# Sparse expert stage reworked: fp32 row gather and fp32 transposes, up-projection with the weights stationary so the hidden tile needs no transpose, shorter slot pipeline

A Trainium2 kernel in raw Bass, reviewed for correctness before it was run.

## The reference

~~~python
import numpy as np
import jax
import jax.numpy as jnp
def _softmax(x, axis=-1):
    return jax.nn.softmax(x, axis=axis)
def _gelu(x):
    return jax.nn.gelu(x, approximate=True)
def _silu(x):
    return jax.nn.silu(x)
def _sigmoid(x):
    return jax.nn.sigmoid(x)
def _layernorm(x, axis=-1, eps=1e-05):
    m = jnp.mean(x, axis=axis, keepdims=True)
    v = jnp.var(x, axis=axis, keepdims=True)
    return (x - m) / jnp.sqrt(v + eps)
def _scatter_add(tgt, idx, src, axis=0):
    return tgt.at[idx].add(src)
def _segment_sum(src, seg, n):
    return jax.ops.segment_sum(src, seg, n)
kernel_name = 'mk_xattn_ffn_d1_seqx_r4_575066'
def setup_inputs(seed: int=0):
    np.random.seed(seed)
    _w = jnp.asarray
    def _rec_inputs():
        import jax
        import jax.numpy as jnp
        _rk = jax.random.key(seed)
        x = 7.22e-05 + 1 * jax.random.normal(jax.random.fold_in(_rk, 1), (4, 1024, 256), jnp.float32)
        _lenS = 1024 - jax.random.randint(jax.random.fold_in(_rk, 7), (4,), 0, max(1, 1024 // 4) + 1, jnp.int32)
        _lenS2 = 64 - jax.random.randint(jax.random.fold_in(_rk, 8), (4,), 0, max(1, 64 // 4) + 1, jnp.int32)
        _ctx_768P = jax.random.normal(jax.random.fold_in(_rk, 11), (4, 16, 192), jnp.float32)
        _ctx_768c = jax.random.dirichlet(jax.random.fold_in(_rk, 511), 0.3 * jnp.ones((16,), jnp.float32), (4, 64))
        _ctx_768t = jnp.einsum('bsk,bkd->bsd', _ctx_768c, _ctx_768P)
        _ctx_768t = _ctx_768t * jax.lax.rsqrt(jnp.mean(jnp.square(_ctx_768t)) + 1e-12) * 0.953939
        ctx_768 = -0.000191848 + 0.999787 * (_ctx_768t + 0.3 * jax.random.normal(jax.random.fold_in(_rk, 611), (4, 64, 192), jnp.float32))
        return (x, ctx_768)
    x, ctx_768 = _rec_inputs()
    def _L0_xattn_setup():
        import jax, jax.numpy as jnp
        import numpy as np
        NUM_HEADS = 16
        CLAMP = 10000.0
        key = jax.random.key(seed)
        ks = jax.random.split(key, 8)
        B, Nq, Nkv, Cq, Ckv = (4, 512, 512, 256, 192)
        s_q = 1.0 / np.sqrt(Cq)
        s_kv = 1.0 / np.sqrt(Ckv)
        return {'query': jax.random.normal(ks[0], (B, Nq, Cq), jnp.float32), 'key_value': jax.random.normal(ks[1], (B, Nkv, Ckv), jnp.float32), 'Wq': jax.random.normal(ks[2], (Cq, Cq), jnp.float32) * s_q, 'bq': jnp.zeros((Cq,), jnp.float32), 'Wk': jax.random.normal(ks[3], (Ckv, Cq), jnp.float32) * s_kv, 'bk': jnp.zeros((Cq,), jnp.float32), 'Wv': jax.random.normal(ks[4], (Ckv, Cq), jnp.float32) * s_kv, 'bv': jnp.zeros((Cq,), jnp.float32), 'Wo': jax.random.normal(ks[5], (Cq, Cq), jnp.float32) * s_q, 'bo': jnp.zeros((Cq,), jnp.float32)}
    _L0_xattn_all = _L0_xattn_setup()
    _L0_xattn_in = {k: v for k, v in _L0_xattn_all.items() if k in ('Wq', 'bq', 'Wk', 'bk', 'Wv', 'bv', 'Wo', 'bo')}
    del _L0_xattn_all
    def _L0_ffn_setup():
        import jax, jax.numpy as jnp
        import numpy as np
        E = 8
        TOP_K = 2
        SCALE = 1.0
        def _swiglu(x, wg, wu, wd):
            gate = jax.nn.silu(x @ wg.T)
            up = x @ wu.T
            return gate * up @ wd.T
        key = jax.random.key(seed)
        ks = jax.random.split(key, 8)
        B, L, D, H = (2, 512, 256, 512)
        s = 0.02
        return {'x': jax.random.normal(ks[0], (B, L, D), jnp.float32), 'gate_w': jax.random.normal(ks[1], (E, D), jnp.float32) * s, 'sh_gate': jax.random.normal(ks[2], (H, D), jnp.float32) * s, 'sh_up': jax.random.normal(ks[3], (H, D), jnp.float32) * s, 'sh_down': jax.random.normal(ks[4], (D, H), jnp.float32) * s, 'eg': jax.random.normal(ks[5], (E, H, D), jnp.float32) * s, 'eu': jax.random.normal(ks[6], (E, H, D), jnp.float32) * s, 'ed': jax.random.normal(ks[7], (E, D, H), jnp.float32) * s}
    _L0_ffn_all = _L0_ffn_setup()
    _L0_ffn_in = {k: v for k, v in _L0_ffn_all.items() if k in ('gate_w', 'sh_gate', 'sh_up', 'sh_down', 'eg', 'eu', 'ed')}
    del _L0_ffn_all
    return {'x': x, 'ctx_768': ctx_768, 'L0_xattn_Wq': _L0_xattn_in['Wq'], 'L0_xattn_bq': _L0_xattn_in['bq'], 'L0_xattn_Wk': _L0_xattn_in['Wk'], 'L0_xattn_bk': _L0_xattn_in['bk'], 'L0_xattn_Wv': _L0_xattn_in['Wv'], 'L0_xattn_bv': _L0_xattn_in['bv'], 'L0_xattn_Wo': _L0_xattn_in['Wo'], 'L0_xattn_bo': _L0_xattn_in['bo'], 'L0_ffn_gate_w': _L0_ffn_in['gate_w'], 'L0_ffn_sh_gate': _L0_ffn_in['sh_gate'], 'L0_ffn_sh_up': _L0_ffn_in['sh_up'], 'L0_ffn_sh_down': _L0_ffn_in['sh_down'], 'L0_ffn_eg': _L0_ffn_in['eg'], 'L0_ffn_eu': _L0_ffn_in['eu'], 'L0_ffn_ed': _L0_ffn_in['ed']}
def reference(x, ctx_768, L0_xattn_Wq, L0_xattn_bq, L0_xattn_Wk, L0_xattn_bk, L0_xattn_Wv, L0_xattn_bv, L0_xattn_Wo, L0_xattn_bo, L0_ffn_gate_w, L0_ffn_sh_gate, L0_ffn_sh_up, L0_ffn_sh_down, L0_ffn_eg, L0_ffn_eu, L0_ffn_ed):
    import jax
    import jax.numpy as jnp
    def _L0_xattn_ref(query, key_value, Wq, bq, Wk, bk, Wv, bv, Wo, bo):
        import jax, jax.numpy as jnp
        import numpy as np
        NUM_HEADS = 16
        CLAMP = 10000.0
        B, Nq, Cq = query.shape
        Nkv = key_value.shape[1]
        H = NUM_HEADS
        D = Cq // H
        scale = D ** (-0.5)
        q = (query @ Wq + bq).reshape(B, Nq, H, D).transpose(0, 2, 1, 3)
        k = (key_value @ Wk + bk).reshape(B, Nkv, H, D).transpose(0, 2, 1, 3)
        v = (key_value @ Wv + bv).reshape(B, Nkv, H, D).transpose(0, 2, 1, 3)
        attn = jnp.einsum('bhqd,bhkd->bhqk', q, k) * scale
        attn = jnp.clip(attn, -CLAMP, CLAMP)
        attn = jax.nn.softmax(attn, axis=-1)
        attn = jnp.where(jnp.any(jnp.isnan(attn)), jnp.asarray(1.0 / Nkv, attn.dtype), attn)
        x = jnp.einsum('bhqk,bhkd->bqhd', attn, v).reshape(B, Nq, Cq)
        return x @ Wo + bo
    def _L0_ffn_ref(x, gate_w, sh_gate, sh_up, sh_down, eg, eu, ed):
        import jax, jax.numpy as jnp
        import numpy as np
        E = 8
        TOP_K = 2
        SCALE = 1.0
        def _swiglu(x, wg, wu, wd):
            gate = jax.nn.silu(x @ wg.T)
            up = x @ wu.T
            return gate * up @ wd.T
        B, L, D = x.shape
        T = B * L
        xf = x.reshape(T, D)
        shared = _swiglu(xf, sh_gate, sh_up, sh_down)
        router_logits = xf @ gate_w.T
        router_probs = jax.nn.softmax(router_logits.astype(jnp.float32), axis=-1)
        w, idx = jax.lax.top_k(router_probs, TOP_K)
        w = w / jnp.sum(w, axis=-1, keepdims=True)
        w = w.astype(x.dtype)
        comb = jnp.zeros((T, E), dtype=x.dtype).at[jnp.arange(T)[:, None], idx].add(w)
        g = jax.nn.silu(jnp.einsum('td,ehd->teh', xf, eg))
        u = jnp.einsum('td,ehd->teh', xf, eu)
        eo = jnp.einsum('teh,edh->ted', g * u, ed)
        routed = jnp.einsum('ted,te->td', eo, comb)
        out = shared + SCALE * routed
        return out.reshape(B, L, D)
    x = x + _L0_xattn_ref(_layernorm(x, axis=-1), ctx_768, L0_xattn_Wq, L0_xattn_bq, L0_xattn_Wk, L0_xattn_bk, L0_xattn_Wv, L0_xattn_bv, L0_xattn_Wo, L0_xattn_bo)
    x = x + _L0_ffn_ref(_layernorm(x, axis=-1), L0_ffn_gate_w, L0_ffn_sh_gate, L0_ffn_sh_up, L0_ffn_sh_down, L0_ffn_eg, L0_ffn_eu, L0_ffn_ed)
    return x
_drawn_inputs = setup_inputs
def setup_inputs(seed=0):
    import zlib
    import numpy as np
    out = dict(_drawn_inputs(seed))
    spreads = {'L0_xattn_bq': (0.0, 0.34),
     'L0_xattn_bk': (0.0, 0.8),
     'L0_xattn_bv': (0.0, 0.1),
     'L0_xattn_bo': (0.0, 0.1)}
    factors = {'L0_ffn_gate_w': 4.356,
     'L0_ffn_sh_gate': 2.757,
     'L0_ffn_sh_up': 2.734,
     'L0_ffn_sh_down': 2.733,
     'L0_ffn_eg': 3.819,
     'L0_ffn_eu': 3.755,
     'L0_ffn_ed': 3.764}
    for name, (base, spread) in spreads.items():
        noise = np.random.default_rng([zlib.crc32(name.encode()), seed]).standard_normal(out[name].shape)
        drawn = base * np.exp(spread * noise) if base else spread * noise
        out[name] = jnp.asarray(drawn.astype(out[name].dtype))
    for name, factor in factors.items():
        out[name] = (out[name] * factor).astype(out[name].dtype)
    return out
~~~

## The kernel before

This version passed the check below.

Parts that the change does not touch are left out, as marked.

~~~python
from contextlib import ExitStack
import concourse.bass as bass
from concourse import mybir
ALU = mybir.AluOpType
ACT = mybir.ActivationFunctionType
AX = mybir.AxisListType
F32 = mybir.dt.float32
F16 = mybir.dt.float16
I32 = mybir.dt.int32
P = 128
RSQRT_LINKS = 12
MAGIC = 1597463007.0
def build(nc, x, ctx_t, wq, bq, wk, bk, wv, bv, wo, bo, gate_t, w_all, out):
    B, N, C = x.shape
    CK, BK = ctx_t.shape
    KV = BK // B
    E = w_all.shape[0] // 3 - 1
    HD = 16
    D = C // HD
    HF = C // P
    HH = HD // HF
    F = w_all.shape[2] // HF
    FC = F // P
    T = B * N
    NT = T // P
    GT = 4
    GC = GT * P
    NG = NT // GT
    UT = 2
    UC = UT * P
    NU = NT // UT
    UB = NU // B
    JP = 4
    CLIP = 10000.0 * D ** 0.5
    SCALE = D ** -0.5
    EPS = 1e-5
    TOP = 2
    NS = (TOP * NT + E - 1 + 7) // 8 * 8
    NGB = 6
    OW = 2 * D + 2
    x_tiles = x.rearrange("b n c -> (b n) c").rearrange("(t p) c -> p t c", p=P)
    out_tiles = out.rearrange("b n c -> (b n) c").rearrange("(t p) c -> p t c", p=P)
    with ExitStack() as ctx:
        def sb(name, shape, dt):
            return ctx.enter_context(nc.sbuf_tensor(name, shape, dt))
        def sem(name):
            return ctx.enter_context(nc.semaphore(name))
        bank = [ctx.enter_context(nc.psum_tensor(f"bank{i}", [P, 512], F32)) for i in range(8)]
# ... lines 49 to 51 left out
        arena = sb("arena", [P, E * 3 * 2 * 1024], F16)
        w_rt = arena[:, :].rearrange("p (e m s n) -> p e m s n", e=E, m=3, s=2)
        w_qs = arena[:, :].rearrange("p (q s n) -> p q s n", q=3 * E, s=2)
        w_stage = sb("w_stage", [P, 4, 1024], F32)
        logits = sb("logits", [P, NT, E], F32)
        tri = sb("tri", [P, P], F16)
        ones_h = sb("ones_h", [P, P], F16)
        tile_step = sb("tile_step", [P, NT], F32)
        slot_no = sb("slot_no", [P, NS], F32)
        slot_row = sb("slot_row", [P, NT, TOP, 4], I32)
        pos_i = sb("pos_i", [P, TOP, NT], I32)
        slot_e = sb("slot_e", [P, NS], I32)
        map_sb = sb("map_sb", [P, 8, 4], I32)
        stage_w = w_stage[:, :, :].rearrange("p a n -> p (a n)")
        xg = stage_w[:, 0:1024].bitcast(F16).rearrange("p (r n) -> p r n", r=4)
        xgt = stage_w[:, 1024:1536].bitcast(F16).rearrange("p (r s h t) -> p r s h t", r=2, s=2, h=HF)
        ht = stage_w[:, 1536:2560].bitcast(F16).rearrange("p (r s f t) -> p r s f t", r=2, s=2, f=FC)
        y_sb = stage_w[:, 2560:3584].rearrange("p (r c) -> p r c", r=4)
        yd = arena[:, 0:4 * 2 * GT * C].bitcast(F32).rearrange("p (r k t c) -> p r k t c", r=2, k=TOP, t=GT)
        rows_d = nc.dram_tensor("rows_d", (T, 2 * C), F16, kind="Internal").ap()
        map_d = nc.dram_tensor("map_d", (NS * P, 4), I32, kind="Internal").ap()
        y_d = nc.dram_tensor("y_d", (TOP * T + NS * P, C), F32, kind="Internal").ap()
        ident = sb("ident", [P, P], F16)
        gate_hl = sb("gate_hl", [P, 2, HF, E], F16)
        gate_f = sb("gate_f", [P, HF, E], F32)
        used = [0]
        def carve(shape, dt, parts=P):
            n = 1
            for s in shape:
                n *= s
            cols = n * (2 if dt in (F32, I32) else 1)
            a = arena[0:parts, used[0]:used[0] + cols]
            used[0] += (cols + 15) // 16 * 16
# ... lines 85 to 245 left out
        pad_stored = sem("pad_stored")
        x2_stored = [sem("x2_stored0"), sem("x2_stored1")]
        pick_ready = sem("pick_ready")
        count_ready = sem("count_ready")
        place_ready = sem("place_ready")
        map_stored = sem("map_stored")
        map_loaded = [sem(f"map_loaded{i}") for i in range(8)]
        x_got = [sem(f"x_got{i}") for i in range(4)]
        y_out = [sem(f"y_out{i}") for i in range(4)]
        sp_xt = sem("sp_xt")
        sp_xt_copied = sem("sp_xt_copied")
        sp_up = sem("sp_up")
        sp_silu = sem("sp_silu")
        sp_h = sem("sp_h")
        sp_hh = sem("sp_hh")
        sp_hl = sem("sp_hl")
        sp_ht = sem("sp_ht")
        sp_ht_copied = sem("sp_ht_copied")
        sp_down = sem("sp_down")
        sp_y = sem("sp_y")
        yd_loaded = [sem("yd_loaded0"), sem("yd_loaded1")]
        yd_link = sem("yd_link")
        fin_ready = sem("fin_ready")
        block = ctx.enter_context(nc.Block())
        LAST_LAG = 5
        N_CONST = 28
        N_KV = 17
        def batches(eng, body):
            body(0)
            with eng.Fori(1, B) as b:
                body(b)
        def run_units(eng, body):
            for u in range(2 * UB):
                body(u, u % UB)
            with eng.Fori(2, B) as b:
                for s in range(UB):
                    body(UB * b + s, s)
            for s in range(LAST_LAG):
                body(NU + s, s % UB)
        def apart(eng, sem_, value, settled, count):
            if not isinstance(value, int):
                value = eng.to_reg(value)
            eng.wait_ge(settled, count)
            eng.wait_ge(sem_, value)
        def run_slots(eng, body):
            for i in range(-1, 8):
                body(i // 8, i % 8)
            with eng.Fori(1, NS // 8 - 1) as it:
                for s in range(8):
                    body(it, s)
            for i in range(NS - 8, NS + 2):
                body(i // 8, i % 8)
        def has(i, ahead):
            return not isinstance(i, int) or 0 <= i + ahead < NS
        def old(u, least):
            return not isinstance(u, int) or u >= least
        def known(u, lag):
# ... lines 303 to 312 left out
        def _(sp):
# ... lines 314 to 332 left out
            for g in range(1, NG):
                if g >= 2:
                    sp.wait_ge(x_loaded[g % 2], 16 * (g // 2))
                sp.dma_start(x_sb[:, g * GT:(g + 1) * GT, :],
                             x_tiles[:, g * GT:(g + 1) * GT, :]).then_inc(x_loaded[g % 2], 16)
            sp.wait_ge(const_ready, N_CONST)
            sp.dma_start(map_d.rearrange("(i p) w -> p i w", p=P),
                         pad_row).then_inc(pad_stored, 16)
            def load_w(q):
                if q >= 4:
                    sp.wait_ge(w_lo, q - 3)
                sp.dma_start(w_stage[:, q % 4, :], w_all[q]).then_inc(w_loaded[q % 4], 16)
            for q in range(3):
                load_w(q)
            rows_t = rows_d.rearrange("(t p) c -> p t c", p=P)
            def store_rows(v, s):
                sp.wait_ge(x2l_ready, v + 1)
                sp.dma_start(rows_t[:, bass.ts(v, UT), :],
                             x2_hl[:, s % 2].rearrange("p t a c -> p t (a c)")).then_inc(x2_stored[s % 2], 16)
            for s in range(UB):
                store_rows(s, s)
            with sp.Fori(1, B) as b:
                for s in range(UB):
                    store_rows(UB * b + s, s)
            for q in range(3, 3 * (E + 1)):
                load_w(q)
            sp.wait_ge(map_stored, 16 * TOP * NT)
            def load_map(it, s):
                i = 8 * it + s
                if not isinstance(it, int):
                    sp.wait_ge(y_out[s % 4], 16 * (2 * it + s // 4 - 1))
                sp.dma_start(map_sb[:, s, :], map_d[bass.ts(i, P), :]).then_inc(map_loaded[s], 16)
            for s in range(8):
# ... lines 366 to 376 left out
                                 x_sb[:, (g - 2) * GT:(g - 1) * GT, :]).then_inc(out_stored, 16)
                if g < NG:
                    for k in range(TOP):
                        sp.dma_start(yd[:, g % 2, k], y_t[k, :, g * GT:(g + 1) * GT, :]
                                     ).then_inc(yd_loaded[g % 2], 16)
            sp.wait_ge(out_stored, 16 * NG)
        @block.gpsimd
        def _(pool):
            pool.memset(ident[:, :], 0.0).then_inc(const_ready, 1)
            pool.memset(head_mask, 1.0).then_inc(const_ready, 1)
            pool.memset(neg_ind, 0.0).then_inc(const_ready, 1)
            pool.memset(ones_r, 1.0).then_inc(const_ready, 1)
            pool.memset(m_t.bitcast(F32), 0.0).then_inc(const_ready, 1)
            pool.memset(ones_f, 1.0).then_inc(const_ready, 1)
            pool.memset(v_blk_h, 0.0).then_inc(const_ready, 1)
            pool.memset(v_blk_l, 0.0).then_inc(const_ready, 1)
            pool.iota(rank[:, :], pattern=[[-1, E]], base=E, channel_multiplier=0,
                      allow_small_or_imprecise_dtypes=True).then_inc(const_ready, 1)
            pool.memset(tri[:, :], 1.0).then_inc(const_ready, 1)
            pool.memset(ones_h[:, :], 1.0).then_inc(const_ready, 1)
            pool.memset(one_et, 1.0).then_inc(const_ready, 1)
            pool.memset(pad_row, 0).then_inc(const_ready, 1)
            pool.iota(tile_step[:, :], pattern=[[P, NT]], base=0, channel_multiplier=0,
                      allow_small_or_imprecise_dtypes=True).then_inc(const_ready, 1)
            pool.iota(slot_no[:, :], pattern=[[1, NS]], base=0, channel_multiplier=0,
                      allow_small_or_imprecise_dtypes=True).then_inc(const_ready, 1)
            for k in range(TOP):
                pool.iota(slot_row[:, :, k, 0], pattern=[[P, NT]], base=0, channel_multiplier=1).then_inc(const_ready, 1)
                pool.iota(slot_row[:, :, k, 1], pattern=[[P, NT]], base=k * T,
                          channel_multiplier=1).then_inc(const_ready, 1)
            pool.memset(slot_row[:, :, :, 3], 0).then_inc(const_ready, 1)
            pool.wait_ge(const_ready, 20)
            pool.iota(pad_row[:, :, 1], pattern=[[P, NS]], base=TOP * T, channel_multiplier=1).then_inc(const_ready, 1)
            pool.affine_select(out=tri[:, :], in_=tri[:, :], compare_op=ALU.is_gt, fill=0.0, base=0,
                               pattern=[[1, P]], channel_multiplier=-1).then_inc(const_ready, 1)
            pool.affine_select(out=ident[:, :], in_=ident[:, :], compare_op=ALU.not_equal, fill=1.0, base=0,
                               pattern=[[-1, P]], channel_multiplier=1).then_inc(const_ready, 1)
            pool.affine_select(out=head_mask, in_=head_mask, compare_op=ALU.is_ge, fill=0.0, base=0,
                               pattern=[[-D, HH]], channel_multiplier=1).then_inc(const_ready, 1)
            pool.wait_ge(const_ready, 24)
            pool.affine_select(out=head_mask, in_=head_mask, compare_op=ALU.is_ge, fill=0.0, base=D - 1,
                               pattern=[[D, HH]], channel_multiplier=-1).then_inc(const_ready, 1)
            pool.affine_select(out=neg_ind, in_=neg_ind, compare_op=ALU.not_equal, fill=-1.0, base=0,
                               pattern=[[-2, HD // 2], [-1, 2], [0, KV]],
                               channel_multiplier=1).then_inc(const_ready, 1)
            for h2 in range(2):
                pool.wait_ge(const_ready, N_CONST - 2 + h2)
                pool.memset(v_blk_h[h2 * KV:(h2 + 1) * KV, :, :, 2 * D + h2:2 * D + h2 + 1],
                            1.0).then_inc(const_ready, 1)
            pool.wait_ge(bo_copied, 1)
            def phase1(b):
                for s in range(2):
                    n = 2 * b + s
                    pool.wait_ge(xnh_ready, n + 1)
                    if not isinstance(b, int):
                        pool.wait_ge(xt_ready, GT * (n - 1))
                    pool.tensor_tensor(xn_l[:, s], xn[:, s], xn_h[:, s], ALU.subtract).then_inc(xnl_ready, 1)
                    xg = x_sb[:, bass.ts(n, GT), :]
                    pool.tensor_tensor(xg, xg, bo_bc.unsqueeze(1).to_broadcast([P, GT, C]),
                                       ALU.add).then_inc(bo_added, 1)
                    for hf in range(HF):
                        pool.wait_ge(qh_ready, HF * n + hf + 1)
                        pool.tensor_tensor(qx[:, 1, hf, bass.ts(n, GC)], q_f[:, s, hf],
                                           qx[:, 0, hf, bass.ts(n, GC)], ALU.subtract).then_inc(ql_ready, 1)
            batches(pool, phase1)
            def phase2(u, s):
                for jp in range(JP):
                    k = JP * u + jp
                    if jp == 1 and known(u, 2):
                        par = s % 2
                        pool.wait_ge(oh_ready, u - 1)
                        if old(u, 4):
                            pool.wait_ge(ot_ready, u - 3)
                        pool.tensor_tensor(o_l[:, par], o_f[:, par], o_h[:, par], ALU.subtract).then_inc(ol_ready, 1)
                    if jp == 2 and known(u, 4):
                        par = s % 2
                        pool.wait_ge(x2h_ready, u - 3)
                        if old(u, 6):
                            pool.wait_ge(x2t_ready, u - 5)
                        pool.tensor_tensor(x2_l[:, par], x2[:, par], x2_h[:, par], ALU.subtract).then_inc(x2l_ready, 1)
                    if known(u, 0):
                        pool.wait_ge(ph_ready, k + 1)
                        if old(u, 1):
                            pool.wait_ge(pv_ready, k - 3)
                        pool.tensor_tensor(p_l[:, jp], p_f[:, jp], p_h[:, jp], ALU.subtract).then_inc(pl_ready, 1)
            run_units(pool, phase2)
            pool.wait_ge(pad_stored, 16)
            pool.wait_ge(place_ready, 1)
            for t in range(NT):
                for k in range(TOP):
# ... lines 467 to 469 left out
            for r in range(2):
                pool.wait_ge(x2_stored[r], 16 * (NU // 2))
            pool.wait_ge(w_lo, 3 * (E + 1))
            def gather(it, s):
                i = 8 * it + s
                apart(pool, map_loaded[s], 16 * (it + 1), place_ready, 1)
                if isinstance(i, int) and i == 4:
                    pool.wait_ge(sp_xt, 1)
                pool.indirect_dma_start(
                    out=xg[:, s % 4], out_offset=None, in_=rows_d,
                    in_offset=bass.IndirectOffsetOnAxis(ap=map_sb[:, s, 0:1], axis=0)).then_inc(x_got[s % 4], 16)
            def scatter(i, s):
                apart(pool, sp_y, i + 1, place_ready, 1)
# ... lines 483 to 496 left out
        def _(act):
# ... lines 498 to 501 left out
            for b in range(B):
                act.wait_ge(v_ready, b + 1)
                act.copy(v_f[:, b], bank[2 + b][:, 0:C]).then_inc(v_copied, 1)
            act.wait_ge(bo_ready, 1)
            act.copy(bo_bc, bank[6][:, 0:C]).then_inc(bo_copied, 1)
            act.wait_ge(const_ready, N_CONST)
            def phase1(b):
                loop = not isinstance(b, int)
                for s in range(2):
                    n = 2 * b + s
                    act.wait_ge(xn_ready, n + 1)
                    if loop:
                        act.wait_ge(xt_ready, GT * (n - 1))
                    act.copy(xn_h[:, s], xn[:, s]).then_inc(xnh_ready, 1)
                    for i in range(GT):
                        act.wait_ge(xt_ready, GT * n + i + 1)
# ... lines 518 to 522 left out
                    for hf in range(HF):
# ... lines 524 to 526 left out
                        act.activation(q_f[:, s, hf], bank[2 + hf][:, :], ACT.Identity, bias=bq_c[:, hf:hf + 1],
                                       accum_out=q_sum[:, bass.ds(HF * n + hf, 1)]).then_inc(qf_ready, 1)
                        act.wait_ge(qf_ready, HF * n + hf + 1)
                        act.copy(qx[:, 0, hf, bass.ts(n, GC)], q_f[:, s, hf]).then_inc(qh_ready, 1)
                    if loop or s == 1:
                        act.wait_ge(mt_ready, n)
                        act.copy(m_t[0:HD, bass.ts(n - 1, GC)], bank[6][0:HD, 0:256].bitcast(F16)).then_inc(mt_copied, 1)
            batches(act, phase1)
            act.wait_ge(mt_ready, NG)
            act.copy(m_t[0:HD, bass.ts(NG - 1, GC)], bank[6][0:HD, 0:256].bitcast(F16)).then_inc(mt_copied, 1)
            act.wait_ge(scale_ready, 1)
            def phase2(u, s):
                for jp in range(JP):
                    k = JP * u + jp
                    if jp == 0 and known(u, 2):
                        act.wait_ge(of_ready, u - 1)
                        if old(u, 4):
                            act.wait_ge(ot_ready, u - 3)
                        act.copy(o_h[:, s % 2], o_f[:, s % 2]).then_inc(oh_ready, 1)
                    if jp == 0 and known(u, 4):
                        act.wait_ge(x2_ready, u - 3)
                        if old(u, 6):
                            act.wait_ge(x2t_ready, u - 5)
                            act.wait_ge(x2_stored[s % 2], 8 * (u - s % 2 - 4))
                        act.copy(x2_h[:, s % 2], x2[:, s % 2]).then_inc(x2h_ready, 1)
                    if jp == 1 and known(u, 5):
                        act.wait_ge(x2t_ready, u - 4)
                        for t in range(UT):
                            i = act.copy(qx[:, :, :, bass.ts(UT * (u - 5) + t, P)],
                                         bank[6][:, 256 * t:256 * t + 256].bitcast(F16).rearrange(
                                             "p (s h q) -> p s h q", s=2, h=HF))
                        i.then_inc(x2t_copied, 1)
                    if jp == 3 and known(u, 2):
                        act.wait_ge(ot_ready, u - 1)
                        if old(u, 4):
                            act.wait_ge(y_ready, u - 3)
                        act.copy(o_t[:, s % 2], bank[6][:, :].bitcast(F16).rearrange(
                            "p (t s h q) -> p t s h q", t=UT, s=2, h=HF)).then_inc(ot_copied, 1)
                    if known(u, 0):
# ... lines 566 to 571 left out
                        if old(u, 1):
                            act.wait_ge(pv_ready, k - 3)
                        act.copy(p_h[:, jp], p_f[:, jp]).then_inc(ph_ready, 1)
            run_units(act, phase2)
            def split_hi(w, q, turn):
                act.wait_ge(w_loaded[q], 16 * turn)
                act.copy(w, w_stage[:, q, :]).then_inc(w_hi, 1)
            for q in range(3):
                split_hi(w_sh[:, q, 0, :], q, 1)
# ... lines 581 to 583 left out
            for r in range(2):
                act.wait_ge(x2_stored[r], 16 * (NU // 2))
            def shared(gp, split):
                loop = not isinstance(gp, int) or gp > 0
                for s in range(2):
                    for hc in range(FC):
# ... lines 590 to 594 left out
                        if split:
                            q = s * FC + hc
                            split_hi(w_qs[:, bass.ds(k, 1), 0, :].squeeze(1), (q + 3) % 4,
                                     2 * gp + (q + 3) // 4 + 1)
                        act.wait_ge(hf_ready, k + 1)
                        if loop or s > 0 or hc > 1:
                            act.wait_ge(down_used, k - 1)
                        act.copy(h_h[:, hc % 2], h_f[:, hc % 2]).then_inc(hh_ready, 1)
            shared(0, True)
            with act.Fori(1, NGB // 2) as gp:
                shared(gp, True)
            act.wait_ge(w_lo, 3 * (E + 1))
            act.wait_ge(down_used, FC * NGB)
            def slot(it, s):
                i = 8 * it + s
                if has(i, 1):
                    r = (s + 1) % 2
                    act.wait_ge(sp_xt, i + 2)
                    if old(i, 1):
                        act.wait_ge(sp_up, i)
                    act.copy(xgt[:, r], bank[4][:, 0:256].bitcast(F16).rearrange(
                        "p (s h t) -> p s h t", s=2, h=HF)).then_inc(sp_xt_copied, 1)
                if has(i, 0):
                    act.wait_ge(sp_up, i + 1)
                    if old(i, 2):
                        act.wait_ge(sp_h, i - 1)
                    act.activation(act_g[:, s % 2], bank[s % 2][:, :], ACT.Silu).then_inc(sp_silu, 1)
                if has(i, -1):
                    r = (s + 1) % 2
                    act.wait_ge(sp_ht, i)
                    if old(i, 3):
                        act.wait_ge(sp_down, i - 2)
                    act.copy(ht[:, r], bank[5][:, :].bitcast(F16).rearrange(
                        "p (s f t) -> p s f t", s=2, f=FC)).then_inc(sp_ht_copied, 1)
                if has(i, 0):
                    act.wait_ge(sp_h, i + 1)
                    if old(i, 2):
                        act.wait_ge(sp_ht, i - 1)
                    act.copy(h_h[:, s % 2], h_f[:, s % 2]).then_inc(sp_hh, 1)
            run_slots(act, slot)
            shared(NGB // 2, False)
        @block.vector
        def _(dve):
            links = [0]
            def link(ins):
                links[0] += 1
                ins.then_inc(dve_link, 1)
                dve.wait_ge(dve_link, links[0])
            dve.wait_ge(kv_loaded, 16 * N_KV)
            for w, hl in ((wq_f, wq_hl), (wo_f, wo_hl), (gate_f[:, :, :], gate_hl[:, :, :, :])):
                link(dve.tensor_copy(hl[:, 0], w))
                dve.tensor_tensor(hl[:, 1], w, hl[:, 0], ALU.subtract).then_inc(proj_split, 1)
            dve.wait_ge(k_copied, HF)
            dve.wait_ge(const_ready, N_CONST)
            link(dve.tensor_copy(k_h, k_f))
            link(dve.tensor_tensor(k_l, k_f, k_h, ALU.subtract))
# ... lines 651 to 659 left out
            for h2 in range(2):
# ... lines 661 to 664 left out
                dve.tensor_copy(v_blk_h[r, :, :, c], vh).then_inc(vblk_ready, 1)
                dve.tensor_tensor(v_blk_l[r, :, :, c], vf, vh, ALU.subtract).then_inc(vblk_ready, 1)
            LN1_LINKS = 2 * GT + RSQRT_LINKS
            def row_max(n, s):
# ... lines 669 to 712 left out
            def phase2(u, s):
# ... lines 714 to 719 left out
                for jp in range(JP):
                    k = JP * u + jp
                    par = (s + 1) % 2
                    if jp == 1 and known(u, 3):
# ... lines 724 to 730 left out
                        for t in range(UT):
                            link2(dve.bn_stats(stats[:, par, t], x_sb[:, bass.ds(UT * (u - 3) + t, 1), :].squeeze(1)),
                                  t == UT - 1)
                    if jp == 2 and known(u, 3):
                        dve.memset(carrier, 0.0)
                        for t in range(UT):
                            link2(dve.bn_aggr(mean_var[:, par, t], stats[:, par, t]), t == UT - 1)
                        rsqrt(dve, link2, mean_var[:, par, 0:UT, 1], var_eps[:, par, 0:UT],
                              bits[:, par, 0:UT], newton[:, par, 0:UT], rstd[:, par, 0:UT])
                    if jp == 3 and known(u, 3):
                        if old(u, 5):
                            dve.wait_ge(x2l_ready, u - 4)
                        for t in range(UT):
                            ins = dve.tensor_scalar(x2[:, par, t], x_sb[:, bass.ds(UT * (u - 3) + t, 1), :].squeeze(1),
                                                    mean_var[:, par, t, 0:1], rstd[:, par, t:t + 1],
                                                    ALU.subtract, ALU.mult)
                        ins.then_inc(x2_ready, 1)
                    if jp == 3 and known(u, 1):
                        dve.wait_ge(pv_ready, JP * u)
                        for t in range(UT):
                            ins = dve.reciprocal(r_sum[:, par, t].rearrange("p (j h) -> p j h", h=2),
                                                 bank[4 + t][:, 0:HD // 2 * OW].rearrange(
                                                     "p (j w) -> p j w", w=OW)[:, :, 2 * D:OW])
# ... lines 754 to 800 left out
            dve.tensor_tensor(pick_et.rearrange("p e t -> p t e"), pick1, pick2,
                              ALU.add).then_inc(pick_ready, 1)
            dve.tensor_tensor(w2[:, :], m2[:, :], m1[:, :], ALU.subtract).then_inc(route_in, 1)
            dve.wait_ge(route_exp, 1)
            link3(dve.tensor_scalar(w1[:, :], w2[:, :], 1.0, None, ALU.add))
# ... lines 806 to 838 left out
            link3(dve.tensor_reduce(pos_et.rearrange(flat)[:, 0:NS], cmp_s, AX.X, ALU.add))
            dve.tensor_copy(slot_e[:, :], pos_et.rearrange(flat)[:, 0:NS]).then_inc(place_ready, 1)
            def split_lo(w, w_high, q, count):
                dve.wait_ge(w_hi, count)
                dve.tensor_tensor(w, w_stage[:, q, :], w_high, ALU.subtract).then_inc(w_lo, 1)
            for q in range(3):
                split_lo(w_sh[:, q, 1, :], w_sh[:, q, 0, :], q, q + 1)
            def shared(gp, split, between=None):
                loop = not isinstance(gp, int) or gp > 0
                for s in range(2):
                    n = 2 * gp + s
                    for hc in range(FC):
# ... lines 851 to 862 left out
                        dve.tensor_tensor(h_l[:, hc % 2], h_f[:, hc % 2], h_h[:, hc % 2],
                                          ALU.subtract).then_inc(hl_ready, 1)
                        if between is not None:
                            between()
                    dve.wait_ge(down_used, FC * (n + 1))
                    for i in range(GT // 2):
                        xt = x_sb[:, bass.ds(GT * n + 2 * i, 2), :]
# ... lines 870 to 874 left out
                shared(gp, True)
            def slot(it, s):
                i = 8 * it + s
                if has(i, 0):
                    dve.wait_ge(sp_silu, i + 1)
                    if old(i, 2):
                        dve.wait_ge(sp_hh, i - 1)
                    dve.tensor_tensor(h_f[:, s % 2], bank[2 + s % 2][:, :], act_g[:, s % 2],
                                      ALU.mult).then_inc(sp_h, 1)
                if has(i, -2):
                    r = (s + 2) % 4
                    dve.wait_ge(sp_down, i - 1)
                    if old(i, 6):
                        dve.wait_ge(y_out[r], 16 * (2 * it + (s - 2) // 4))
                    m = (s - 2) % 8
                    dve.wait_ge(map_loaded[m], 16 * (it + (s - 2) // 8 + 1))
                    dve.tensor_scalar(y_sb[:, r], bank[6 + s % 2][:, 0:C], map_sb[:, m, 2:3].bitcast(F32),
                                      None, ALU.mult).then_inc(sp_y, 1)
                if has(i, 0):
                    dve.wait_ge(sp_hh, i + 1)
                    if old(i, 2):
                        dve.wait_ge(sp_ht, i - 1)
                    dve.tensor_tensor(h_l[:, s % 2], h_f[:, s % 2], h_h[:, s % 2],
                                      ALU.subtract).then_inc(sp_hl, 1)
            run_slots(dve, slot)
            done = [0]
            def finish():
                g = done[0]
                if g >= NG:
                    return
                done[0] = g + 1
# ... lines 906 to 919 left out
        def _(pe):
            def mm(o, a, b, first, last, check=False):
                return pe.matmul(o, a, b, start=first, stop=last, skip_group_check=not check)
            pe.wait_ge(kv_loaded, 16 * N_KV)
            pe.wait_ge(const_ready, N_CONST)
            for hf in range(HF):
                mm(bank[hf][:, 0:BK], wk_a[:, bass.ts(hf, P)], ctx_a, True, False)
                mm(bank[hf][:, 0:BK], wk_b[:, bass.ts(hf, P)], ctx_b, False, True).then_inc(k_ready, 1)
            for b in range(B):
                o = bank[2 + b][:, 0:C]
                mm(o, ctx2_a[:, b].rearrange("p a k -> p (a k)"), wv_a, True, False)
                mm(o, ctx2_b[:, b].rearrange("p a k -> p (a k)"), wv_b, False, False)
                mm(o, ones_r, bv_r, False, True).then_inc(v_ready, 1)
            mm(bank[6][:, 0:C], ones_r, bo_r, True, True).then_inc(bo_ready, 1)
            pe.wait_ge(proj_split, 3)
            pe.wait_ge(kblk_ready, 2 * B * HF)
            pe.wait_ge(v_copied, B)
            pe.wait_ge(bo_copied, 1)
            THREE = ((0, 0), (0, 1), (1, 0))
# ... lines 939 to 984 left out
            pe.wait_ge(qf_ready, NG * HF)
            mm(bank[7][:, 0:HF * NG + HF], ones_f, q_sum, True, True).then_inc(flag_ready, 1)
            max_t(NG - 1, 1)
            pe.wait_ge(mt_copied, NG)
# ... lines 989 to 1030 left out
            def unit(u, s, b, b_prev):
                for jp in range(JP):
# ... lines 1033 to 1040 left out
                    if jp == 0 and known(u, 5):
                        pe.wait_ge(x2l_ready, u - 4)
                        if known(u, 3):
                            pe.wait_ge(ot_copied, u - 2)
# ... lines 1045 to 1099 left out
            mm(bank[7][:, 0:E * NT], tri[:, :], a_et, True, True)
            mm(bank[7][:, E * NT:2 * E * NT], ones_h[:, :], a_et, False, True).then_inc(count_ready, 1)
            def up(n, hc):
                k = FC * n + hc
# ... lines 1104 to 1124 left out
            def shared(gp):
                for s in range(2):
                    n = 2 * gp + s
                    up(n, 0)
                    for hc in range(1, FC):
                        up(n, hc)
                        down(n, s, hc - 1)
                    down(n, s, FC - 1)
            pe.wait_ge(w_lo, 3)
            pe.wait_ge(place_ready, 1)
            shared(0)
            with pe.Fori(1, NGB // 2) as gp:
                shared(gp)
            pe.wait_ge(w_lo, 3 * (E + 1))
            pe.wait_ge(ffn_added, NGB)
            expert = {}
            def slot(it, s):
                i = 8 * it + s
                if has(i, 0):
                    apart(pe, sp_xt_copied, i + 1, place_ready, 1)
                    if old(i, 2):
                        pe.wait_ge(sp_h, i - 1)
                    e = pe.value_load(slot_e[0:1, bass.ds(i, 1)], min_val=0, max_val=E - 1)
                    for m in range(2):
                        for j, (a, c) in enumerate(THREE):
                            for hf in range(HF):
                                ins = mm(bank[2 * m + s % 2][:, :], xgt[:, s % 2, c, hf],
                                         w_rt[:, bass.ds(e, 1), m, a, bass.ts(hf, F)].squeeze(1),
                                         j == 0 and hf == 0, j == 2 and hf == HF - 1)
                    ins.then_inc(sp_up, 1)
                if has(i, 1):
                    r = (s + 1) % 4
                    pe.wait_ge(x_got[r], 16 * (2 * it + (s + 1) // 4 + 1))
                    if has(i, 0):
                        pe.wait_ge(sp_xt_copied, i + 1)
                    for sp_ in range(2):
                        for hf in range(HF):
                            c = (sp_ * HF + hf)
                            ins = pe.transpose(bank[4][:, 64 * c:64 * c + 64].bitcast(F16),
                                               xg[:, r, bass.ts(c, P)], ident[:, :])
                    ins.then_inc(sp_xt, 1)
                if has(i, -2):
                    apart(pe, sp_ht_copied, i - 1, place_ready, 1)
                    if old(i, 4):
                        pe.wait_ge(sp_y, i - 3)
                    e = pe.value_load(slot_e[0:1, bass.ds(i - 2, 1)], min_val=0, max_val=E - 1)
                    for j, (a, c) in enumerate(THREE):
                        for f in range(FC):
                            ins = mm(bank[6 + s % 2][:, 0:C], ht[:, s % 2, c, f],
                                     w_rt[:, bass.ds(e, 1), 2, a, bass.ts(f, C)].squeeze(1),
                                     j == 0 and f == 0, j == 2 and f == FC - 1)
                    ins.then_inc(sp_down, 1)
                if has(i, -1):
                    pe.wait_ge(sp_hl, i)
                    if old(i, 2):
                        pe.wait_ge(sp_ht_copied, i - 1)
                    for sp_ in range(2):
                        for f in range(FC):
                            c = (sp_ * FC + f) * 64
                            ins = pe.transpose(bank[5][:, c:c + 64].bitcast(F16),
                                               (h_h, h_l)[sp_][:, (s + 1) % 2, bass.ts(f, P)], ident[:, :])
                    ins.then_inc(sp_ht, 1)
            run_slots(pe, slot)
            pe.wait_ge(sp_y, NS)
            shared(NGB // 2)
def kernel(**inputs):
    import numpy as np
    import concourse.bacc as bacc
    from concourse import mybir as mb
    from concourse.bass_utils import run_bass_kernel_spmd as run
    a = {k: np.asarray(v) for k, v in inputs.items()}
# ... lines 1196 to 1211 left out
    aps = [nc.dram_tensor(f"in_{k}", v.shape, mb.dt.from_np(v.dtype), kind="ExternalInput").ap()
           for k, v in arrays.items()]
    out = nc.dram_tensor("out_0", a['x'].shape, mb.dt.float32, kind="ExternalOutput").ap()
# ... lines 1215 to 1218 left out
~~~

## The change

The routed-expert slots stop transposing the hidden activations. The up-projection now holds the weights stationary and streams the tokens, so its PSUM output is already hidden-by-token and feeds the down-projection directly. Token rows are stored and gathered in fp32, transposed once with an fp32 identity, and split into fp16 high and low halves while leaving PSUM (ScalarE copy, VectorE subtract). The transpose runs two slots ahead through four `xgt` buffers and two PSUM banks, and the down-projection moves one slot closer.

~~~diff
--- before.py
+++ after.py
@@ -62,17 +62,17 @@
         pos_i = sb("pos_i", [P, TOP, NT], I32)
         slot_e = sb("slot_e", [P, NS], I32)
         map_sb = sb("map_sb", [P, 8, 4], I32)
         stage_w = w_stage[:, :, :].rearrange("p a n -> p (a n)")
-        xg = stage_w[:, 0:1024].bitcast(F16).rearrange("p (r n) -> p r n", r=4)
-        xgt = stage_w[:, 1024:1536].bitcast(F16).rearrange("p (r s h t) -> p r s h t", r=2, s=2, h=HF)
-        ht = stage_w[:, 1536:2560].bitcast(F16).rearrange("p (r s f t) -> p r s f t", r=2, s=2, f=FC)
+        xg = stage_w[:, 0:1024].rearrange("p (r n) -> p r n", r=4)
+        xgt = stage_w[:, 1024:2048].bitcast(F16).rearrange("p (r s h t) -> p r s h t", r=4, s=2, h=HF)
         y_sb = stage_w[:, 2560:3584].rearrange("p (r c) -> p r c", r=4)
         yd = arena[:, 0:4 * 2 * GT * C].bitcast(F32).rearrange("p (r k t c) -> p r k t c", r=2, k=TOP, t=GT)
-        rows_d = nc.dram_tensor("rows_d", (T, 2 * C), F16, kind="Internal").ap()
+        rows_d = nc.dram_tensor("rows_d", (T, C), F32, kind="Internal").ap()
         map_d = nc.dram_tensor("map_d", (NS * P, 4), I32, kind="Internal").ap()
         y_d = nc.dram_tensor("y_d", (TOP * T + NS * P, C), F32, kind="Internal").ap()
         ident = sb("ident", [P, P], F16)
+        ident_f = sb("ident_f", [P, P], F32)
         gate_hl = sb("gate_hl", [P, 2, HF, E], F16)
         gate_f = sb("gate_f", [P, HF, E], F32)
         used = [0]
         def carve(shape, dt, parts=P):
@@ -252,24 +252,23 @@
         map_loaded = [sem(f"map_loaded{i}") for i in range(8)]
         x_got = [sem(f"x_got{i}") for i in range(4)]
         y_out = [sem(f"y_out{i}") for i in range(4)]
         sp_xt = sem("sp_xt")
-        sp_xt_copied = sem("sp_xt_copied")
+        sp_xh = sem("sp_xh")
+        sp_xl = sem("sp_xl")
         sp_up = sem("sp_up")
         sp_silu = sem("sp_silu")
         sp_h = sem("sp_h")
         sp_hh = sem("sp_hh")
         sp_hl = sem("sp_hl")
-        sp_ht = sem("sp_ht")
-        sp_ht_copied = sem("sp_ht_copied")
         sp_down = sem("sp_down")
         sp_y = sem("sp_y")
         yd_loaded = [sem("yd_loaded0"), sem("yd_loaded1")]
         yd_link = sem("yd_link")
         fin_ready = sem("fin_ready")
         block = ctx.enter_context(nc.Block())
         LAST_LAG = 5
-        N_CONST = 28
+        N_CONST = 30
         N_KV = 17
         def batches(eng, body):
             body(0)
             with eng.Fori(1, B) as b:
@@ -287,9 +286,9 @@
                 value = eng.to_reg(value)
             eng.wait_ge(settled, count)
             eng.wait_ge(sem_, value)
         def run_slots(eng, body):
-            for i in range(-1, 8):
+            for i in range(-2, 8):
                 body(i // 8, i % 8)
             with eng.Fori(1, NS // 8 - 1) as it:
                 for s in range(8):
                     body(it, s)
@@ -345,11 +344,10 @@
             for q in range(3):
                 load_w(q)
             rows_t = rows_d.rearrange("(t p) c -> p t c", p=P)
             def store_rows(v, s):
-                sp.wait_ge(x2l_ready, v + 1)
-                sp.dma_start(rows_t[:, bass.ts(v, UT), :],
-                             x2_hl[:, s % 2].rearrange("p t a c -> p t (a c)")).then_inc(x2_stored[s % 2], 16)
+                sp.wait_ge(x2_ready, v + 1)
+                sp.dma_start(rows_t[:, bass.ts(v, UT), :], x2[:, s % 2]).then_inc(x2_stored[s % 2], 16)
             for s in range(UB):
                 store_rows(s, s)
             with sp.Fori(1, B) as b:
                 for s in range(UB):
@@ -382,8 +380,9 @@
             sp.wait_ge(out_stored, 16 * NG)
         @block.gpsimd
         def _(pool):
             pool.memset(ident[:, :], 0.0).then_inc(const_ready, 1)
+            pool.memset(ident_f[:, :], 0.0).then_inc(const_ready, 1)
             pool.memset(head_mask, 1.0).then_inc(const_ready, 1)
             pool.memset(neg_ind, 0.0).then_inc(const_ready, 1)
             pool.memset(ones_r, 1.0).then_inc(const_ready, 1)
             pool.memset(m_t.bitcast(F32), 0.0).then_inc(const_ready, 1)
@@ -404,17 +403,18 @@
                 pool.iota(slot_row[:, :, k, 0], pattern=[[P, NT]], base=0, channel_multiplier=1).then_inc(const_ready, 1)
                 pool.iota(slot_row[:, :, k, 1], pattern=[[P, NT]], base=k * T,
                           channel_multiplier=1).then_inc(const_ready, 1)
             pool.memset(slot_row[:, :, :, 3], 0).then_inc(const_ready, 1)
-            pool.wait_ge(const_ready, 20)
+            pool.wait_ge(const_ready, 21)
             pool.iota(pad_row[:, :, 1], pattern=[[P, NS]], base=TOP * T, channel_multiplier=1).then_inc(const_ready, 1)
             pool.affine_select(out=tri[:, :], in_=tri[:, :], compare_op=ALU.is_gt, fill=0.0, base=0,
                                pattern=[[1, P]], channel_multiplier=-1).then_inc(const_ready, 1)
-            pool.affine_select(out=ident[:, :], in_=ident[:, :], compare_op=ALU.not_equal, fill=1.0, base=0,
-                               pattern=[[-1, P]], channel_multiplier=1).then_inc(const_ready, 1)
+            for eye in (ident, ident_f):
+                pool.affine_select(out=eye[:, :], in_=eye[:, :], compare_op=ALU.not_equal, fill=1.0, base=0,
+                                   pattern=[[-1, P]], channel_multiplier=1).then_inc(const_ready, 1)
             pool.affine_select(out=head_mask, in_=head_mask, compare_op=ALU.is_ge, fill=0.0, base=0,
                                pattern=[[-D, HH]], channel_multiplier=1).then_inc(const_ready, 1)
-            pool.wait_ge(const_ready, 24)
+            pool.wait_ge(const_ready, 26)
             pool.affine_select(out=head_mask, in_=head_mask, compare_op=ALU.is_ge, fill=0.0, base=D - 1,
                                pattern=[[D, HH]], channel_multiplier=-1).then_inc(const_ready, 1)
             pool.affine_select(out=neg_ind, in_=neg_ind, compare_op=ALU.not_equal, fill=-1.0, base=0,
                                pattern=[[-2, HD // 2], [-1, 2], [0, KV]],
@@ -546,9 +546,8 @@
                     if jp == 0 and known(u, 4):
                         act.wait_ge(x2_ready, u - 3)
                         if old(u, 6):
                             act.wait_ge(x2t_ready, u - 5)
-                            act.wait_ge(x2_stored[s % 2], 8 * (u - s % 2 - 4))
                         act.copy(x2_h[:, s % 2], x2[:, s % 2]).then_inc(x2h_ready, 1)
                     if jp == 1 and known(u, 5):
                         act.wait_ge(x2t_ready, u - 4)
                         for t in range(UT):
@@ -606,31 +605,23 @@
             act.wait_ge(w_lo, 3 * (E + 1))
             act.wait_ge(down_used, FC * NGB)
             def slot(it, s):
                 i = 8 * it + s
-                if has(i, 1):
-                    r = (s + 1) % 2
-                    act.wait_ge(sp_xt, i + 2)
-                    if old(i, 1):
-                        act.wait_ge(sp_up, i)
-                    act.copy(xgt[:, r], bank[4][:, 0:256].bitcast(F16).rearrange(
-                        "p (s h t) -> p s h t", s=2, h=HF)).then_inc(sp_xt_copied, 1)
                 if has(i, 0):
                     act.wait_ge(sp_up, i + 1)
                     if old(i, 2):
                         act.wait_ge(sp_h, i - 1)
                     act.activation(act_g[:, s % 2], bank[s % 2][:, :], ACT.Silu).then_inc(sp_silu, 1)
-                if has(i, -1):
-                    r = (s + 1) % 2
-                    act.wait_ge(sp_ht, i)
-                    if old(i, 3):
-                        act.wait_ge(sp_down, i - 2)
-                    act.copy(ht[:, r], bank[5][:, :].bitcast(F16).rearrange(
-                        "p (s f t) -> p s f t", s=2, f=FC)).then_inc(sp_ht_copied, 1)
+                if has(i, 2):
+                    r = (s + 2) % 4
+                    act.wait_ge(sp_xt, i + 3)
+                    if old(i, 2):
+                        act.wait_ge(sp_up, i - 1)
+                    act.copy(xgt[:, r, 0].rearrange("p h t -> p (h t)"), bank[4 + s % 2][:, 0:C]).then_inc(sp_xh, 1)
                 if has(i, 0):
                     act.wait_ge(sp_h, i + 1)
                     if old(i, 2):
-                        act.wait_ge(sp_ht, i - 1)
+                        act.wait_ge(sp_down, i - 1)
                     act.copy(h_h[:, s % 2], h_f[:, s % 2]).then_inc(sp_hh, 1)
             run_slots(act, slot)
             shared(NGB // 2, False)
         @block.vector
@@ -739,8 +730,9 @@
                               bits[:, par, 0:UT], newton[:, par, 0:UT], rstd[:, par, 0:UT])
                     if jp == 3 and known(u, 3):
                         if old(u, 5):
                             dve.wait_ge(x2l_ready, u - 4)
+                            dve.wait_ge(x2_stored[par], 8 * (u - 3 - par))
                         for t in range(UT):
                             ins = dve.tensor_scalar(x2[:, par, t], x_sb[:, bass.ds(UT * (u - 3) + t, 1), :].squeeze(1),
                                                     mean_var[:, par, t, 0:1], rstd[:, par, t:t + 1],
                                                     ALU.subtract, ALU.mult)
@@ -880,8 +872,15 @@
                     if old(i, 2):
                         dve.wait_ge(sp_hh, i - 1)
                     dve.tensor_tensor(h_f[:, s % 2], bank[2 + s % 2][:, :], act_g[:, s % 2],
                                       ALU.mult).then_inc(sp_h, 1)
+                if has(i, 2):
+                    r = (s + 2) % 4
+                    dve.wait_ge(sp_xh, i + 3)
+                    if old(i, 2):
+                        dve.wait_ge(sp_up, i - 1)
+                    dve.tensor_tensor(xgt[:, r, 1].rearrange("p h t -> p (h t)"), bank[4 + s % 2][:, 0:C],
+                                      xgt[:, r, 0].rearrange("p h t -> p (h t)"), ALU.subtract).then_inc(sp_xl, 1)
                 if has(i, -2):
                     r = (s + 2) % 4
                     dve.wait_ge(sp_down, i - 1)
                     if old(i, 6):
@@ -892,9 +891,9 @@
                                       None, ALU.mult).then_inc(sp_y, 1)
                 if has(i, 0):
                     dve.wait_ge(sp_hh, i + 1)
                     if old(i, 2):
-                        dve.wait_ge(sp_ht, i - 1)
+                        dve.wait_ge(sp_down, i - 1)
                     dve.tensor_tensor(h_l[:, s % 2], h_f[:, s % 2], h_h[:, s % 2],
                                       ALU.subtract).then_inc(sp_hl, 1)
             run_slots(dve, slot)
             done = [0]
@@ -1140,51 +1139,40 @@
             expert = {}
             def slot(it, s):
                 i = 8 * it + s
                 if has(i, 0):
-                    apart(pe, sp_xt_copied, i + 1, place_ready, 1)
+                    apart(pe, sp_xl, i + 1, place_ready, 1)
                     if old(i, 2):
                         pe.wait_ge(sp_h, i - 1)
                     e = pe.value_load(slot_e[0:1, bass.ds(i, 1)], min_val=0, max_val=E - 1)
                     for m in range(2):
-                        for j, (a, c) in enumerate(THREE):
-                            for hf in range(HF):
-                                ins = mm(bank[2 * m + s % 2][:, :], xgt[:, s % 2, c, hf],
-                                         w_rt[:, bass.ds(e, 1), m, a, bass.ts(hf, F)].squeeze(1),
-                                         j == 0 and hf == 0, j == 2 and hf == HF - 1)
+                        for f in range(FC):
+                            for j, (a, c) in enumerate(THREE):
+                                for hf in range(HF):
+                                    ins = mm(bank[2 * m + s % 2][:, bass.ts(f, P)],
+                                             w_rt[:, bass.ds(e, 1), m, a, hf * F + f * P:hf * F + f * P + P].squeeze(1),
+                                             xgt[:, s % 4, c, hf],
+                                             f == 0 and j == 0 and hf == 0, j == 2 and hf == HF - 1)
                     ins.then_inc(sp_up, 1)
-                if has(i, 1):
-                    r = (s + 1) % 4
-                    pe.wait_ge(x_got[r], 16 * (2 * it + (s + 1) // 4 + 1))
-                    if has(i, 0):
-                        pe.wait_ge(sp_xt_copied, i + 1)
-                    for sp_ in range(2):
-                        for hf in range(HF):
-                            c = (sp_ * HF + hf)
-                            ins = pe.transpose(bank[4][:, 64 * c:64 * c + 64].bitcast(F16),
-                                               xg[:, r, bass.ts(c, P)], ident[:, :])
+                if has(i, 2):
+                    r = (s + 2) % 4
+                    pe.wait_ge(x_got[r], 16 * (2 * it + (s + 2) // 4 + 1))
+                    if old(i, 0):
+                        pe.wait_ge(sp_xl, i + 1)
+                    for hf in range(HF):
+                        ins = pe.transpose(bank[4 + s % 2][:, bass.ts(hf, P)], xg[:, r, bass.ts(hf, P)], ident_f[:, :])
                     ins.then_inc(sp_xt, 1)
-                if has(i, -2):
-                    apart(pe, sp_ht_copied, i - 1, place_ready, 1)
-                    if old(i, 4):
-                        pe.wait_ge(sp_y, i - 3)
-                    e = pe.value_load(slot_e[0:1, bass.ds(i - 2, 1)], min_val=0, max_val=E - 1)
+                if has(i, -1):
+                    apart(pe, sp_hl, i, place_ready, 1)
+                    if old(i, 3):
+                        pe.wait_ge(sp_y, i - 2)
+                    e = pe.value_load(slot_e[0:1, bass.ds(i - 1, 1)], min_val=0, max_val=E - 1)
                     for j, (a, c) in enumerate(THREE):
                         for f in range(FC):
-                            ins = mm(bank[6 + s % 2][:, 0:C], ht[:, s % 2, c, f],
+                            ins = mm(bank[6 + (s + 1) % 2][:, 0:C], (h_h, h_l)[c][:, (s + 1) % 2, bass.ts(f, P)],
                                      w_rt[:, bass.ds(e, 1), 2, a, bass.ts(f, C)].squeeze(1),
                                      j == 0 and f == 0, j == 2 and f == FC - 1)
                     ins.then_inc(sp_down, 1)
-                if has(i, -1):
-                    pe.wait_ge(sp_hl, i)
-                    if old(i, 2):
-                        pe.wait_ge(sp_ht_copied, i - 1)
-                    for sp_ in range(2):
-                        for f in range(FC):
-                            c = (sp_ * FC + f) * 64
-                            ins = pe.transpose(bank[5][:, c:c + 64].bitcast(F16),
-                                               (h_h, h_l)[sp_][:, (s + 1) % 2, bass.ts(f, P)], ident[:, :])
-                    ins.then_inc(sp_ht, 1)
             run_slots(pe, slot)
             pe.wait_ge(sp_y, NS)
             shared(NGB // 2)
 def kernel(**inputs):
~~~

## The check

The check is the build for the chip, then a run in the instruction-level simulator with its race detector on. The run must end, and the outputs must be finite and agree with the reference within bounds. The ways it can end:

A. it passes
B. a data race: two accesses to the same memory (SBUF, PSUM or DRAM) that nothing orders, a PSUM bank conflict among them
C. a semaphore race: a wait that different increments can meet, or an increment or clear that is not ordered with a wait and can change what the wait sees
D. deadlock or hang: instructions wait on each other for ever, whether the build finds the cycle, the simulator stops, or the run times out
E. NaN or inf turns up in an output or on the way
F. wrong values: finite, but they differ from the reference by more than the check allows
G. a read of memory that was never written or still holds another tile's data, or an access out of bounds
H. the build refuses the kernel: no space, an operand or instruction that the hardware rules do not allow, or a check of the builder such as low-precision accumulation
I. the chip stops the program with an error

## The review, before the run

Sizes: NS = 72, NU = 16, C = 256, F = 512, FC = 4, HF = 2.

**Constants.** The first group now makes 21 increments, and the wait is 21. Then `pad_row`, `tri`, two identities and `head_mask` reach 26, which is waited. Two more give 28, and the h2 loop waits 28 and 29. The total is 30 = `N_CONST`.

**Row store.** SP reads `x2[:, s % 2]` after `x2_ready >= v+1`. VectorE rewrites that half at v = u-3 after `x2_stored[par] >= 8*(u-3-par)`, which is 16 per earlier store of that parity. Store v+2 cannot issue before store v has landed, so the semaphore never counts two DMAs in flight. The ScalarE and Pool readers are covered by `x2l_ready >= u-4`. Dropping the ScalarE wait is safe because `x2_hl` is no longer a DMA source. ScalarE still waits for both `x2_stored` totals before the expert weights enter the arena.

**Slot layout.** `xg` takes columns 0–1023, `xgt` 1024–2047 and `y_sb` 2560–3583 of `stage_w`, all disjoint. Earlier users are closed by the `w_lo` waits.

**PSUM.**
- Banks 4/5: `xt(i+2)` waits `sp_xl >= i+1`, so VectorE has finished slot i. The ScalarE read precedes the VectorE read through `sp_xh`, so the two engines never share the bank.
- Banks 6/7: `down(i-1)` uses the parity of i-1 and waits `sp_y >= i-2`. VectorE reads slot i-2 from `6 + s % 2`, which matches.
- Up groups: only f=0, j=0, hf=0 has start. The Trainium skill's PSUM page says start clears the bits of the whole bank over the written quadrants. Each later f therefore overwrites its own clear columns first and then accumulates. The count matmuls in bank 7 already use this idiom.

**SBUF reuse.**
- `xgt` slot (i+2)%4 was last read by up(i-2), and `sp_up >= i-1` covers both halves.
- `h_h` and `h_l` are released by `sp_down >= i-1`.
- `act_g` is released by `sp_h`.

**Progress.** This deserves the closest look. VectorE now runs `xl(i+2)` before `y(i-2)`, so y(j) needs gather(j+4). If Pool issued gather(n) after scatter(n-4), the stage would lock up. Pool's loop is not shown, but only `i == 4` carries an explicit `pool.wait_ge(sp_xt, 1)`. That implies gather(4) precedes scatter(0), and gather(5) gets its ordering from scatter(0). The distance is therefore five: gather(n) needs y(n-5), which needs gather(n-1). There is no cycle. Reuse of `xg` is also ordered, since y(n-5) follows `xl(n-1)`.

**Prologue and tail.** Trips -2 and -1 perform xt(0) and xt(1) into banks 4 and 5 without waits, which is correct for a first use. `x_got` at i=-2 is 16*(-2+2+1) = 16, and at i=6 it is 48, the third use of ring 0. down(71) runs at i=72 and y(71) at i=73, both inside `NS + 2`.

**Layout.** The stationary slice `hf*F + f*P` is [c, hidden] and the moving `xgt[:, s % 4, c, hf]` is [c, token]. The output is [hidden, token] at f*128. Down uses `h[:, ts(f, P)]` as [hidden, token], the same contract the old `ht` met.

**Build and numerics.** The fp32 transpose has matching input, identity and output dtypes. `ident_f` adds 512 bytes per partition; the visible tensors appear to leave room, though hidden allocations prevent an exact count. The stationary operand now has a register offset from `value_load`. Pad slots gather row 0, so the data are finite. The hi/lo split is equivalent to the old one.

**Least trusted place.** VectorE's new position in the Pool/PE loop comes first. After it come hidden aliases of `x2`, now a DMA source until its store lands, and the SBUF margin.

Chances: A 84, B 5, C 1, D 3, E 0.5, F 2, G 0.5, H 4, I 0.

Forecast: A

## The result

The version passed the check. It also gave the right result on a Trainium2 chip.

## Which parts matter

Each of these was run through the same check:

- the change without its part at lines 349 to 416 (from `sp.wait_ge(x2l_ready, v + 1)`) of the kernel before: was refused by the build ("AssertionError: in_.size() = 131072, out.size() = 65536 in_.shape = (128, 2, 512), out.shape = (128, 2, 256) /   line 1202, in kernel: build(nc, *aps, out) /   line 311, in build: @block.sync")

## Why

The pass fits the counts below. Every slip named here is not run, except the one decided by the build.

**Row store.** `rows_d` is now `(T, C)` in fp32, so each store must move `x2[:, s % 2]`, 2·256 elements per partition. The run without the part from line 349 settles that the two must change together: the old store offered `(128, 2, 512)` to `(128, 2, 256)`, and the build refused it.

VectorE refills half `par` for v = u-3 after `dve.wait_ge(x2_stored[par], 8 * (u - 3 - par))`. There are (v - par)/2 earlier stores of that parity at 16 each, so this waits for all of them. Without the line, `x2` could be rewritten under a DMA still reading it, because the old ScalarE wait guarded only `x2_hl`.

**Constants.** The first group makes 21 increments. `pad_row`, `tri`, two identities and `head_mask` bring 26, two selects 28, and two memsets 30. Had `N_CONST` stayed 28, its waiters could have started before the last two memsets.

**Pipeline order.** The order inside slot i is:
- PE: up(i), xt(i+2), down(i-1).
- ScalarE: silu(i), xh(i+2), hh(i).
- VectorE: h(i), xl(i+2), y(i-2), hl(i).

Each wait among these points to an earlier slot or to an earlier step of the same slot. For example, down(i-1) needs hl(i-1), and y(i-2) needs down(i-2), issued in PE's slot i-1.

The loop through Pool is tighter. VectorE places xl(i+2) before y(i-2), so y(i-2) needs gather(i+2). If Pool placed scatter(i-2) before gather(i+2), each would need the other. Part of Pool's loop is left out. The visible wait at `i == 4` suggests that gather(4) precedes scatter(0), and the run that ended excludes the closed loop.

**PSUM.**
- Banks 4 and 5: xt(i+2) waits `sp_xl >= i+1`, so xl(i) has finished with that parity. xl waits for xh, so ScalarE and VectorE do not read the bank together.
- Banks 6 and 7: down(i-1) waits `sp_y >= i-2`, which is y(i-3), the last reader of that parity. The change from `s % 2` to `(s + 1) % 2` follows the shorter lag. Keeping `s % 2` would have written a bank other than the one y reads.
- Banks 0 to 3: one start, at `f == 0 and j == 0 and hf == 0`, clears the whole bank's written-bits. The first matmul of each later f overwrites its clear columns, and the next five add. If `hf == 0` were dropped from that condition, the second matmul would discard the first product.

**SBUF reuse.** `h_h` and `h_l` are now read by the down-projection instead of by transposes, so `sp_down >= i-1` replaces `sp_ht >= i-1`: down(i-2) has read the half. For `xgt`, `sp_up >= i-1` covers up(i-2). The earlier step in each engine's slot already implies up(i), so that ring has slack.

**Layout.** Stationary [c, hidden] against moving [c, token] gives [hidden, token]. Down uses that as its stationary operand, so the output is [token, C] as before. `(h_h, h_l)[c]` keeps the order of halves that `ht` had.

**Unsettled.** No run shows which new waits are necessary. The one partial run failed at the store's shape, before the identity or the counts in the same part could matter. Orders inside lines left out rest on the pass alone.

## On a chip

A simulator pass alone leaves open real timing: per the Trainium skill's PSUM page, two engines in one bank and quadrant at once raise a collision error and can give wrong data, which the alternating banks and semaphores here are meant to prevent. This version gave the right result on a Trainium2 chip; nothing shown says how many runs that was or how fast it went.

## The review in hindsight

The forecast was right. The step that decided it was the progress argument: "y(j) needs gather(j+4)", followed by the distance of five inferred from the visible `i == 4` wait. It found a place where the transpose's longer lead, with `xl(i+2)` ahead of `y(i-2)` on VectorE, could close a loop through Pool, and named it as least trusted; part of Pool's loop is left out.

The PSUM step was also sound. It noted that one start per bank suffices because each later f first meets clear columns.

One sentence is loose: xt(0) and xt(1) go "into banks 4 and 5 without waits, which is correct for a first use". They do wait on `x_got`, and the banks are not fresh. Phase 2 reads `bank[4 + t]` for the row sums. What orders the earlier users is work before the slots, such as `pe.wait_ge(ffn_added, NGB)` on PE and the gathers that wait for `w_lo`. This did not affect the forecast.

The review gave 8*(u-3-par) as "16 per earlier store of that parity" and the run agrees with it. The SBUF margin it could not count was enough, since the build passed.

## What to carry to other kernels

When a pipeline stage moves closer or further ahead, write each engine's order for one slot and check that every wait points to an earlier step, including the loop through DMA gathers and scatters. When a buffer becomes a DMA source, put a wait for the DMA's completion before whoever rewrites that buffer, and change the store and the DRAM row width together; here the build refused one without the other. When several column groups share a PSUM bank, check where the start flag falls, since it clears the written-bits of the whole bank over the quadrants written.
